# A change to a kernel

A Trainium2 kernel in raw Bass. Each change is traced through the code before it is run; then its result is given, and at the end why.

## The inputs

The reference program's inputs, by name, type and shape:

~~~text
L0_attn_x: float32 [2, 512, 256]
L0_attn_Wqkv: float32 [768, 256]
L0_attn_bqkv: float32 [768]
L0_attn_Wout: float32 [256, 256]
L0_attn_bout: float32 [256]
L0_ffn_router_w: float32 [8, 256]
L0_ffn_w_gate_up: float32 [8, 256, 1024]
L0_ffn_w_down: float32 [8, 512, 256]
L0_ffn_shared_gate_up: float32 [256, 1024]
L0_ffn_shared_down: float32 [512, 256]
~~~

## The kernel

This version passes the check below. Parts that the changes do not touch are left out, as marked.

~~~python
from contextlib import ExitStack
import concourse.bass as bass
from concourse import mybir
ALU = mybir.AluOpType
ACT = mybir.ActivationFunctionType
AX = mybir.AxisListType
F32 = mybir.dt.float32
F32R = mybir.dt.float32r
BF16 = mybir.dt.bfloat16
U32 = mybir.dt.uint32
PE_ENGINE = mybir.EngineType.PE
P = 128
# ... lines 13 to 31 stand in the diff
    NT = NB * S // P
    TB = S // P
    KC = D // P
    E, _, F2 = w_gate_up.shape
    F = F2 // 2
    FC = F // P
    SLOTS = NT + E - 1
    NG = 4
# ... lines 40 to 42 left out
    with ctx:
        def sem(name):
            return ctx.enter_context(nc.semaphore(name))
        BASE = 16512
        KB = 1024
        def at(name, shape, dt, offset):
            return nc.alloc_sbuf_tensor_at(name, shape, dt, offset=BASE + offset)
        x_sb = at("x_sb", [P, NT, D], F32, 0)
# ... lines 51 to 57 stand in the diff
        sgu_raw = at("sgu_raw", [P, KC, F2], F32, 32 * KB)
        sgu_lo = at("sgu_lo", [P, KC, F2], F32R, 32 * KB)
        sdn_raw = at("sdn_raw", [P, FC, D], F32, 40 * KB)
        sdn_lo = at("sdn_lo", [P, FC, D], F32R, 40 * KB)
# ... lines 62 to 68 left out
        v_sb = at("v_sb", [P, NT, H, 32], F32, 96 * KB)
        pT = at("pT", [P, 5, 1024], F32, 112 * KB)
        oT_sb = at("oT_sb", [P, 2, S], F32, 132 * KB)
        ysh_sb = at("ysh_sb", [P, NT, D], F32, 96 * KB)
# ... lines 73 to 99 left out
        ident = little("ident", [P, P], F32, 4)
# ... lines 101 to 118 left out
        lt_b = little("lt_b", [P, P], BF16, 2)
        ones_b = little("ones_b", [P, P], BF16, 2)
        logits = little("logits", [P, NT, E], F32, 4)
        top = little("top", [P, NT], F32, 4)
        hit = little("hit", [P, NT, E], F32, 4)
        onehot = little("onehot", [P, NT, E], F32, 4)
        onehot_b = little("onehot_b", [P, NT, E], BF16, 2)
        first = little("first", [P, NT], F32, 4)
        gate = little("gate", [P, NT], F32, 4)
# ... lines 128 to 137 left out
        pos_u = little("pos_u", [P, NT], U32, 4)
# ... lines 139 to 142 left out
        ps = ctx.enter_context(nc.psum_tensor("ps", [P, 8, 512], F32))
        st_ps = [ps[:, 2 * i:2 * i + 2, :] for i in range(2)]
        m_ps = [ps[:, 4 + i, :] for i in range(2)]
        o_ps = ps[:, 6, :]
        t_ps = ps[:, 7, :]
        xs_dram = nc.dram_tensor("xs_dram", (SLOTS * P, D), F32).ap()
        y_dram = nc.dram_tensor("y_dram", (SLOTS * P, D), F32).ap()
# ... lines 150 to 152 left out
        bo_loaded = sem("bo_loaded")
        wgu_loaded = sem("wgu_loaded")
# ... lines 155 to 158 left out
        dve_step = sem("dve_step")
# ... lines 160 to 162 left out
        var_ready = sem("var_ready")
        rstd_ready = sem("rstd_ready")
        norm_ready = sem("norm_ready")
# ... lines 166 to 169 left out
        m_reduced = sem("m_reduced")
        mT_filled = sem("mT_filled")
        mT_act = sem("mT_act")
        mT_dve = sem("mT_dve")
        max_placed = sem("max_placed")
        st_filled = sem("st_filled")
        exp_done = sem("exp_done")
        causal_done = sem("causal_done")
        pv_done = sem("pv_done")
        oT_copied = sem("oT_copied")
        o_filled = sem("o_filled")
        o_normed = sem("o_normed")
        sh_hi = sem("sh_hi")
        sh_lo = sem("sh_lo")
        post_filled = sem("post_filled")
        post_act = sem("post_act")
        post_dve = sem("post_dve")
        hT_hi_ready = sem("hT_hi_ready")
        hT_lo_ready = sem("hT_lo_ready")
        onehot_ready = sem("onehot_ready")
        top_ready = sem("top_ready")
        gate_ready = sem("gate_ready")
# ... lines 192 to 197 left out
        y_gathered = [sem(f"y_gathered{t}") for t in range(NT)]
# ... lines 199 to 201 left out
        for b in range(NB):
            prep_units += [(f"X{b}{kc}", "AD") for kc in range(KC)]
            prep_units += [(f"QK{b}{mt}", "AD") for mt in range(4)]
            prep_units += [(f"V{b}{i}", "D") for i in range(2)]
# ... lines 206 to 223 stand in the diff
                post_units += [(f"g{s + 1}", "A")]
            post_units += [(f"ht{s}", "D")]
            if s + 2 < SLOTS:
                post_units += [(f"xt{s + 2}", "A")]
# ... lines 228 to 235 stand in the diff
                    ([0, 2], 1), ([1, 3], 1), ([0, 2, 1, 3], 0)]
        def st_plan(u):
# ... lines 238 to 242 left out
        def pt_place(j, kt):
            for u in range(5):
                for j2, kt2, i, c in st_plan(u):
                    if (j2, kt2) == (j, kt):
                        return u, 512 * i + c
# ... lines 248 to 252 left out
        def _(sp):
# ... lines 254 to 256 left out
            sp.wait_ge(zero_ready, 1)
            sp.dma_start(xs_dram.rearrange("(s p) d -> p s d", p=P),
                         zero_sb[:, :].unsqueeze(1).to_broadcast([P, SLOTS, D])).then_inc(slots_zeroed, 16)
            sp.wait_ge(prep_filled, len(prep_units))
            sp.wait_ge(prep_dve, prep.emptied("SK17", "D"))
# ... lines 262 to 275 stand in the diff
                sp.wait_ge(mT_dve, g + 1)
                for par in range(2):
                    for row, src in ((48, mT_hi), (49, mT_lo)):
                        r = 64 * par + row
                        dst = q_op[b][r:r + 1, 2 * gi:2 * gi + 2, :].bitcast(F32)
# ... lines 281 to 297 stand in the diff
                    sp.wait_ge(post_filled, post.filled(f"xt{s - 3}"))
                sp.dma_start(xin[:, s % 3, :], xs_dram[s * P:s * P + P, :]).then_inc(xin_loaded[s % 3], 16)
            for s in range(3):
                load_slots(s)
            for s in range(SLOTS):
                if s + 3 < SLOTS:
                    load_slots(s + 3)
                sp.wait_ge(post_act, post.emptied(f"dn{s}", "A"))
                sp.dma_start(y_dram[s * P:s * P + P, :], ysl[:, s % 2, :]).then_inc(y_stored[s % 2], 16)
            for t in range(NT):
                b, i = divmod(t, TB)
                sp.wait_ge(final_ready, t + 1)
                sp.dma_start(out[b, i * P:i * P + P, :], x_sb[:, t, :]).then_inc(out_stored, 16)
            sp.wait_ge(out_stored, 16 * NT)
        @block.gpsimd
        def _(pool):
            steps = 0
            def step(ins):
                nonlocal steps
                steps += 1
                ins.then_inc(pool_step, 1)
# ... lines 319 to 321 left out
            pool.wait_ge(pool_step, steps)
            step(pool.affine_select(out=ident[:, :], in_=ident[:, :], compare_op=ALU.not_equal, fill=1.0,
# ... lines 324 to 333 stand in the diff
            step(pool.memset(k_rows[:, :], 1.0))
            step(pool.memset(v_sb[:, :, :, 16:32], 1.0))
# ... lines 336 to 349 left out
            for r in (48, 49):
                pool.wait_ge(pool_step, steps)
                step(pool.affine_select(out=k_ones[:, :], in_=k_ones[:, :], compare_op=ALU.not_equal, fill=1.0,
# ... lines 353 to 359 stand in the diff
                    view = pT[:, u, :].rearrange("p (i c) -> p i c", i=2)[:, :, 0:P]
                    pattern = [[0, 2], [1, P]]
                elif u < 4:
                    view = pT[:, u, :].rearrange("p (i c) -> p i c", i=2)[:, :, 0:2 * P]
# ... lines 364 to 369 left out
            def shared_lo(n):
                for c in n:
# ... lines 372 to 377 left out
                    pool.tensor_tensor(o, r, h.bitcast(F32), ALU.subtract).then_inc(sh_lo, 1)
            for g in range(GROUPS):
                for u in range(5):
# ... lines 381 to 388 stand in the diff
            step(pool.memset(ones_b[:, :], 1.0))
            step(pool.memset(ones_e[:, :], 1.0))
            step(pool.iota(desc[:, :], [[-1, E]], base=E, channel_multiplier=0, allow_small_or_imprecise_dtypes=True))
            step(pool.iota(thr[:, :], [[P, E]], base=0, channel_multiplier=0, allow_small_or_imprecise_dtypes=True))
            step(pool.iota(slot_no[:, :], [[1, 16]], base=0, channel_multiplier=0, allow_small_or_imprecise_dtypes=True))
# ... lines 394 to 416 stand in the diff
            act.dma_start(wout_raw[:, :, :], Wout.rearrange("(r p) d -> p r d", p=P)).then_inc(w_loaded, 16)
# ... lines 418 to 420 left out
            def prep_unit(name, out_ap, in_ap, **kw):
                act.wait_ge(prep_filled, prep.filled(name))
# ... lines 423 to 427 left out
            act.wait_ge(prep_filled, prep.filled("RW"))
            act.activation(bqk[:, :], ps[:, prep.bank("RW"), KC * E:KC * E + 4], ACT.Copy).then_inc(bias_loaded, 1)
            prep_unit("RW", rwT_hi[:, :, :].rearrange("p k n -> p (k n)"), ps[:, prep.bank("RW"), 0:KC * E])
            act.wait_ge(bias_loaded, 17)
            for b in range(NB):
# ... lines 433 to 437 left out
                for p in range(8):
                    if p % 2 == 0:
                        prep_unit(f"SQ{b}{p}", q_op[b][:, p, :], ps[:, prep.bank(f"SQ{b}{p}"), :])
                    prep_unit(f"SK{b}{p}", k_op[b][0][:, p, :], ps[:, prep.bank(f"SK{b}{p}"), :],
                              bias=k_ones[:, 0:1], scale=k_rows[:, 0:1])
            def exps(g, u):
# ... lines 444 to 454 stand in the diff
            def max_hi(g):
                act.wait_ge(mT_filled, g + 1)
                if g >= 1:
                    act.wait_ge(max_placed, 64 * g)
                act.activation(mT_hi[:, :], t_ps[0:16, 0:P], ACT.Copy, scale=-1.0).then_inc(mT_act, 1)
            def shared_hi(cs):
                for c in cs:
                    act.wait_ge(shared_loaded, 32)
                    if c < 4:
                        k, half = divmod(c, 2)
                        o, r = (w[:, k, 512 * half:512 * half + 512] for w in (sgu_hi, sgu_raw))
# ... lines 466 to 493 stand in the diff
                act.wait_ge(post_dve, post.emptied(f"U{b}{ft}", "D"))
# ... lines 495 to 518 stand in the diff
                post_unit(f"xt{s}", xinT[:, s % 2, :, :].rearrange("p k t -> p (k t)"),
                          ps[:, post.bank(f"xt{s}"), 0:KC * P])
            def slot_silu(s):
                if s >= 2:
                    act.wait_ge(post_dve, post.emptied(f"u{s - 2}", "D"))
                else:
                    act.wait_ge(post_dve, post.emptied(f"U1{FC - 2 + s}", "D"))
# ... lines 526 to 538 left out
        def _(dve):
            steps = 0
            def step(ins):
                nonlocal steps
                steps += 1
                return ins.then_inc(dve_step, 1)
            def settle():
                dve.wait_ge(dve_step, steps)
            norms = 0
# ... lines 548 to 613 left out
            def maxima(g, banks):
                for i in banks:
                    heads, qt = m_plan()[i]
                    n = M_BANKS * g + i
                    w = P * (qt + 1)
                    dve.wait_ge(m_filled, n + 1)
                    if g >= 2:
                        dve.wait_ge(mT_filled, g - 1)
                    c = 4 * MT_ORDER[heads[0]] + qt
                    dve.tensor_reduce(rmax[:, g % 2, c:c + 4 * (len(heads) - 1) + 1:4],
                                      m_ps[n % 2][:, 0:w * len(heads)].rearrange("p (h c) -> p h c", c=w),
                                      AX.X, ALU.max).then_inc(m_reduced, 1)
            def max_lo(g):
                dve.wait_ge(mT_act, g + 1)
                dve.scalar_tensor_tensor(out=mT_lo[:, :], in0=t_ps[0:16, 0:P], scalar=-1.0,
                                         in1=mT_hi[:, :].bitcast(F32), op0=ALU.mult, op1=ALU.subtract) \
                    .then_inc(mT_dve, 1)
            def normalise(g):
                b, gi = divmod(g, NG)
                dve.wait_ge(o_filled, g + 1)
                blocks = t_ps.rearrange("p (q j c) -> p q j c", q=TB, j=4)
                settle()
                step(dve.reciprocal(orec[:, :].rearrange("p (q j) -> p q j", j=4), blocks[:, :, :, HD]))
                settle()
                dst = tok_sb[:, TB * b:TB * b + TB, 64 * gi:64 * gi + 64].rearrange("p q (j d) -> p q j d", d=HD)
# ... lines 639 to 660 stand in the diff
                    dve.wait_ge(post_filled, post.filled(name))
                    dve.tensor_tensor(tok_sb[:, t:t + 2, :], ps[:, post.bank(name), :].rearrange("p (t d) -> p t d", t=2),
# ... lines 663 to 670 stand in the diff
                for t in batch_tiles(b):
# ... lines 672 to 680 stand in the diff
                dve.wait_ge(post_act, post.emptied(f"G{b}{ft}", "A"))
                if ft >= 2 or b:
                    dve.wait_ge(hT_hi_ready, FC * b + ft - 1)
                    dve.wait_ge(hT_lo_ready, FC * b + ft - 1)
                dve.tensor_tensor(h_sb[:, ft % 2, :], ps[:, post.bank(name), :], silu_sb[:, ft % 2, :], ALU.mult) \
                    .then_inc(post_dve, 1)
            def shared_hidden_lo(b, ft):
                dve.wait_ge(hT_hi_ready, FC * b + ft + 1)
                dve.tensor_tensor(hT_lo[:, ft, :], h_sb[:, ft % 2, :], hT_hi[:, ft, :].bitcast(F32), ALU.subtract) \
                    .then_inc(hT_lo_ready, 1)
            def routing():
                e_bc = [P, NT, E]
                dve.wait_ge(post_dve, post.emptied("R1", "D"))
                dve.wait_ge(rconsts_ready, 1)
                dve.tensor_reduce(top[:, :], logits[:, :, :], AX.X, ALU.max).then_inc(top_ready, 1)
                dve.wait_ge(top_ready, 1)
                step(dve.tensor_tensor(hit[:, :, :], logits[:, :, :], top[:, :].unsqueeze(2).to_broadcast(e_bc), ALU.is_equal))
                settle()
                step(dve.tensor_tensor(hit[:, :, :], hit[:, :, :], desc[:, :].unsqueeze(1).to_broadcast(e_bc), ALU.mult))
                settle()
                step(dve.tensor_reduce(first[:, :], hit[:, :, :], AX.X, ALU.max))
                settle()
                step(dve.tensor_tensor(onehot[:, :, :], hit[:, :, :], first[:, :].unsqueeze(2).to_broadcast(e_bc), ALU.is_equal))
                settle()
                dve.tensor_copy(onehot_b[:, :, :], onehot[:, :, :]).then_inc(onehot_ready, 1)
            def slots():
                dve.wait_ge(post_filled, post.filled("RK"))
                bank = ps[:, post.bank("RK"), :]
                ranks = bank[:, 0:NT * E].rearrange("p (t e) -> p t e", e=E)
# ... lines 710 to 721 left out
                dve.wait_ge(post_dve, post.emptied("RK", "D"))
# ... lines 723 to 726 left out
                dve.tensor_copy(pos_u[:, :], pos_f[:, :]).then_inc(pos_ready, 1)
# ... lines 728 to 731 left out
                settle()
                dve.tensor_scalar(own_u[:, :], own_f[:, :], float(E - 1), None, ALU.min).then_inc(owner_ready, 1)
                dve.wait_ge(gate_ready, 1)
# ... lines 735 to 758 stand in the diff
                dve.wait_ge(post_act, post.emptied(f"g{s}", "A"))
                if s >= 2:
                    dve.wait_ge(post_filled, post.filled(f"ht{s - 2}"))
                else:
                    dve.wait_ge(hT_lo_ready, NB * FC)
                dve.tensor_tensor(h_sb[:, s % 2, :], ps[:, post.bank(name), :], silu_sb[:, s % 2, :], ALU.mult) \
                    .then_inc(post_dve, 1)
            slot_mul(0)
            for s in range(SLOTS):
                name = f"ht{s}"
                dve.wait_ge(post_filled, post.filled(name))
                if s >= 2:
                    dve.wait_ge(post_filled, post.filled(f"dn{s - 2}"))
                dve.tensor_copy(rhT[:, s % 2, :, :].rearrange("p k t -> p (k t)"), ps[:, post.bank(name), :]) \
# ... lines 773 to 787 stand in the diff
                for t in (2 * i, 2 * i + 1):
                    dve.tensor_tensor(x_sb[:, t, :], x_sb[:, t, :], ysh_sb[:, t, :], ALU.add).then_inc(final_ready, 1)
        @block.tensor
        def _(pe):
            def mm(o, lhsT, rhs, start, stop):
                return pe.matmul(o, lhsT, rhs, start=start, stop=stop)
# ... lines 794 to 825 left out
            def hl(hi, lo, *index):
                return hi[index], lo[index]
            every = slice(None)
            for b in range(NB):
                toks = slice(S * b, S * b + S)
# ... lines 831 to 856 left out
            def m_scores(g, banks):
                b, gi = divmod(g, NG)
                for i in banks:
                    heads, qt = m_plan()[i]
                    n = M_BANKS * g + i
                    if n >= 2:
                        pe.wait_ge(m_reduced, n - 1)
                    w = P * (qt + 1)
                    for k, j in enumerate(heads):
                        pair = 2 * gi + j // 2
                        mm(m_ps[n % 2][:, w * k:w * k + w], q_op[b][:, pair, qt * P:qt * P + P],
                           k_op[b][j % 2][:, pair, 0:w], k == 0, False)
                    for k in range(len(heads)):
                        last = mm(m_ps[n % 2][:, w * k + w - P:w * k + w], ident_b[:, :], mask2[:, 0, :],
                                  False, k == len(heads) - 1)
# ... lines 872 to 879 stand in the diff
                n = 5 * g + u
                if u == 0:
                    pe.wait_ge(max_placed, 64 * (g + 1))
                if n >= 2:
                    pe.wait_ge(exp_done, n - 1)
                opened = set()
                plan = st_plan(u)
                for k, (j, kt, i, c) in enumerate(plan):
                    pair = 2 * gi + j // 2
                    w = S - kt * P
                    closes = all(i2 != i for _, _, i2, _ in plan[k + 1:])
                    last = mm(st_ps[n % 2][:, i, c:c + w], k_op[b][j % 2][:, pair, kt * P:kt * P + P],
# ... lines 892 to 913 stand in the diff
                    last = pe.transpose(t_ps[:, P * qt:P * qt + P], oT_sb[:, g % 2, P * qt:P * qt + P], ident[:, :])
# ... lines 915 to 949 stand in the diff
                    for engine, s in (("A", post_act), ("D", post_dve)):
# ... lines 951 to 1005 stand in the diff
                    for n in range(2):
                        c = P * (2 * i + n)
                        last = split_mm(bank[:, D * n:D * n + D],
# ... lines 1009 to 1014 stand in the diff
            def owner(s):
                return nc.values_load(own_u[0:1, s:s + 1], engines=(PE_ENGINE,), min_val=0, max_val=E - 1,
                                      skip_runtime_bounds_check_because="own_u is clamped to 0..E-1 when it is written")
            def slot_xT(s):
# ... lines 1019 to 1022 left out
                last.then_inc(post_filled, 1)
            def slot_half(s, e, half):
                name = f"{'gu'[half]}{s}"
                bank = enter_post(name)
                pe.wait_ge(post_act, post.emptied(f"xt{s}", "A"))
# ... lines 1028 to 1077 left out
~~~

## The check

Each version is built for the chip and then run in the instruction-level simulator with its race detector on. The run must end, and the outputs must be finite and agree with the reference within bounds. A version can fail by a data race, a semaphore race, a deadlock, NaN or inf, wrong values, a read of memory that it has not written, or a refusal by the build. The simulator fills memory that was never written with NaN and refuses most reads of bytes that still belong to an earlier tile.

## Change 1, to the kernel above

~~~diff
--- before.py
+++ after.py
@@ -13,19 +13,21 @@
 NEG = -1e30
 EPS = 1e-5
 class Banks:
-    def __init__(self, units):
+    def __init__(self, units, n_first=0, first=()):
         self.names = [n for n, _ in units]
         self.index = {n: i for i, n in enumerate(self.names)}
         self.who = dict(units)
+        self.banks = [first[i % len(first)] if i < n_first else i % 8 for i in range(len(units))]
     def bank(self, name):
-        return self.index[name] % 8
+        return self.banks[self.index[name]]
     def filled(self, name):
         return self.index[name] + 1
     def emptied(self, name, engine):
         return sum(engine in self.who[n] for n in self.names[: self.index[name] + 1])
     def before(self, name):
-        i = self.index[name] - 8
-        return self.names[i] if i >= 0 else None
+        i = self.index[name]
+        same = [j for j in range(i) if self.banks[j] == self.banks[i]]
+        return self.names[same[-1]] if same else None
 def build_block(nc, x, Wqkv, bqkv, Wout, bout, router_w, w_gate_up, w_down, shared_gate_up, shared_down, out):
     NB, S, D = x.shape
     H, HD = 16, 16
@@ -51,7 +53,8 @@
         tok_sb = at("tok_sb", [P, NT, D], F32, 8 * KB)
         tT_hi = at("tT_hi", [P, KC, NT * P], F32R, 16 * KB)
         tT_lo = at("tT_lo", [P, KC, NT * P], F32R, 24 * KB)
-        yg_sb = at("yg_sb", [P, NT, D], F32, 16 * KB)
+        rowT_hi = [at(f"rowT_hi{b}", [P, KC, S], F32R, (188, 16)[b] * KB) for b in range(NB)]
+        rowT_lo = [at(f"rowT_lo{b}", [P, KC, S], F32R, (192, 24)[b] * KB) for b in range(NB)]
         q_op = [at(f"q_op{b}", [P, 8, S], F32R, (32 + 32 * b) * KB) for b in range(NB)]
         k_op = [[at(f"k_even{b}", [P, 8, S], F32R, (48 + 32 * b) * KB),
                  at(f"k_odd{b}", [P, 8, S], F32R, (188, 16)[b] * KB)] for b in range(NB)]
@@ -206,18 +209,19 @@
             for p in range(8):
                 prep_units += [(f"SQ{b}{p}", "D" if p % 2 else "A"), (f"SK{b}{p}", "AD")]
         prep = Banks(prep_units)
-        post_units = []
-        for b in range(NB):
-            post_units += [(f"A{b}{kc}", "AD") for kc in range(KC)]
-            post_units += [(f"OP{b}{i}", "D") for i in range(2)]
-        for b in range(NB):
-            post_units += [(f"X{b}{kc}", "AD") for kc in range(KC)]
-            post_units += [(f"R{b}", "D")]
-            if b == 1:
-                post_units += [("RK", "D")]
-            for ft in range(FC):
-                post_units += [(f"G{b}{ft}", "A"), (f"U{b}{ft}", "D")]
-            post_units += [(f"DN{b}{i}", "A") for i in range(2)]
+        def attn_out_units(b):
+            return [(f"A{b}{kc}", "AD") for kc in range(KC)] + [(f"OP{b}{i}", "D") for i in range(2)]
+        def router_units(b):
+            return [(f"X{b}{kc}", "AD") for kc in range(KC)] + [(f"R{b}", "D")]
+        def hidden_units(b, fts):
+            return [(f"{n}{b}{ft}", who) for ft in fts for n, who in (("G", "A"), ("U", "D"))]
+        def down_units(b):
+            return [(f"DN{b}{i}", "A") for i in range(2)]
+        post_units = attn_out_units(0) + router_units(0)
+        n_early = len(post_units)
+        post_units += hidden_units(0, [0]) + attn_out_units(1)[:2] + hidden_units(0, [1]) + attn_out_units(1)[2:]
+        post_units += hidden_units(0, [2, 3]) + down_units(0) + router_units(1)
+        post_units += hidden_units(1, [0]) + [("RK", "D")] + hidden_units(1, [1, 2, 3]) + down_units(1)
         post_units += [("xt0", "A"), ("g0", "A"), ("u0", "D"), ("xt1", "A")]
         for s in range(SLOTS):
             if s + 1 < SLOTS:
@@ -228,8 +232,9 @@
             if s + 1 < SLOTS:
                 post_units += [(f"u{s + 1}", "D")]
             post_units += [(f"dn{s}", "A")]
-        post = Banks(post_units)
+        post = Banks(post_units, n_early, (4, 5))
         GROUPS = NB * NG
+        LAG = 3
         M_BANKS = 11
         def m_plan():
             return [([0], 3), ([1], 3), ([2], 3), ([3], 3), ([0], 2), ([1], 2), ([2], 2), ([3], 2),
@@ -262,14 +267,9 @@
             sp.wait_ge(prep_act, prep.emptied("SK17", "A"))
             sp.wait_ge(slots_zeroed, 16)
             wgu_v = wgu_sb[:, :].rearrange("p (e k n) -> p e k n", e=E, k=KC)
-            next_expert = 0
-            def load_wgu(n):
-                nonlocal next_expert
-                for _ in range(n):
-                    if next_expert < E:
-                        sp.dma_start(wgu_v[:, next_expert, :, :],
-                                     w_gate_up[next_expert].rearrange("(k p) n -> p k n", p=P)).then_inc(wgu_loaded, 16)
-                        next_expert += 1
+            def load_wgu(experts):
+                for e in experts:
+                    sp.dma_start(wgu_v[:, e, :, :], w_gate_up[e].rearrange("(k p) n -> p k n", p=P)).then_inc(wgu_loaded, 16)
             for g in range(GROUPS):
                 b, gi = divmod(g, NG)
                 sp.wait_ge(mT_act, g + 1)
@@ -281,17 +281,19 @@
                         sp.dma_start(dst.rearrange("o j (t k) -> o (j t) k", k=P),
                                      src[8 * par:8 * par + 8, :].bitcast(F32)).then_inc(max_placed, 16)
                 if g < 3:
-                    load_wgu(2)
+                    load_wgu((2 * g, 2 * g + 1))
                 if g == 5:
                     sp.wait_ge(st_filled, 5 * NG)
                     sp.dma_start(sgu_raw[:, :, :], shared_gate_up.rearrange("(k p) n -> p k n", p=P)).then_inc(shared_loaded, 16)
                     sp.dma_start(sdn_raw[:, :, :], shared_down.rearrange("(k p) n -> p k n", p=P)).then_inc(shared_loaded, 16)
-                    load_wgu(2)
+                    load_wgu((E - 1,))
                     sp.dma_start(bo_bc[:, :], row_broadcast(bout, 0, D)).then_inc(bo_loaded, 16)
             sp.wait_ge(st_filled, 5 * GROUPS)
             wdn_v = wdn_sb[:, :].rearrange("p (e k n) -> p e k n", e=E, k=FC)
             for e in range(E):
                 sp.dma_start(wdn_v[:, e, :, :], w_down[e].rearrange("(k p) n -> p k n", p=P)).then_inc(wdn_loaded, 16)
+            sp.wait_ge(post_filled, post.filled("U03"))
+            load_wgu((E - 2,))
             sp.wait_ge(scattered, 16 * NT)
             def load_slots(s):
                 if s >= 3:
@@ -324,10 +326,13 @@
                                     base=0, pattern=[[-1, P]], channel_multiplier=1))
             pool.wait_ge(pool_step, steps)
             pool.memset(k_ones[:, :], 0.0).then_inc(consts_ready, 1)
-            def rstd_of(n, tiles):
-                pool.wait_ge(var_ready, n + 1)
+            norms = 0
+            def rstd_of(tiles):
+                nonlocal norms
+                norms += 1
+                pool.wait_ge(var_ready, norms)
                 pool.tensor_tensor(rstd[:, tiles], var_e[:, tiles], mhalf[:, tiles], ALU.pow).then_inc(rstd_ready, 1)
-            rstd_of(0, slice(0, TB))
+            rstd_of(slice(0, TB))
             step(pool.memset(sel[:, :, :, :].bitcast(F32), 0.0))
             step(pool.memset(mask2[:, :, :], 0.0))
             step(pool.memset(ident_b[:, :], 0.0))
@@ -353,7 +358,7 @@
                                         base=-r, pattern=[[-64, 2]], channel_multiplier=1))
             pool.wait_ge(pool_step, steps)
             pool.memset(rmax[:, :, :], 0.0).then_inc(consts_ready, 1)
-            rstd_of(1, slice(TB, 2 * TB))
+            rstd_of(slice(TB, 2 * TB))
             def causal(g, u):
                 pool.wait_ge(exp_done, 5 * g + u + 1)
                 if u < 2:
@@ -381,8 +386,10 @@
                     causal(g, u)
                 if g == 5:
                     shared_lo([0, 1])
+                    rstd_of(slice(0, TB))
                 if g == 6:
                     shared_lo([2, 3])
+                    rstd_of(slice(0, TB))
             shared_lo([4, 5])
             pool.wait_ge(o_filled, GROUPS)
             step(pool.memset(lt_b[:, :], 1.0))
@@ -394,23 +401,22 @@
             pool.wait_ge(pool_step, steps)
             pool.affine_select(out=lt_b[:, :], in_=lt_b[:, :], compare_op=ALU.is_gt, fill=0.0, base=0,
                                pattern=[[1, P]], channel_multiplier=-1).then_inc(rconsts_ready, 1)
-            for n in range(2, 2 + 2 * NB):
-                b = (n - 2) % NB
-                rstd_of(n, slice(TB * b, TB * b + TB))
+            rstd_of(slice(TB, 2 * TB))
+            rstd_of(slice(TB, 2 * TB))
             pool.wait_ge(slots_zeroed, 16)
             pool.wait_ge(pos_ready, 1)
             for t in range(NT):
                 pool.wait_ge(gated_ready, t + 1)
                 pool.indirect_dma_start(xs_dram, bass.IndirectOffsetOnAxis(pos_u[:, t:t + 1], 0),
                                         tok_sb[:, t, :], None).then_inc(scattered, 16)
+            pool.wait_ge(post_act, post.emptied("DN11", "A"))
             pool.wait_ge(y_stored[0], 16 * ((SLOTS + 1) // 2))
             pool.wait_ge(y_stored[1], 16 * (SLOTS // 2))
             for t in range(NT):
-                pool.indirect_dma_start(yg_sb[:, t, :], None, y_dram,
-                                        bass.IndirectOffsetOnAxis(pos_u[:, t:t + 1], 0)).then_inc(y_gathered[t], 16)
-            for n in range(2 + 2 * NB, 2 + 2 * NB + NT // 2):
-                t = 2 * (n - 2 - 2 * NB)
-                rstd_of(n, slice(t, t + 2))
+                pool.indirect_dma_start(ysh_sb[:, t, :], None, y_dram, bass.IndirectOffsetOnAxis(pos_u[:, t:t + 1], 0),
+                                        compute_op=ALU.add).then_inc(y_gathered[t], 16)
+            for t in range(0, NT, 2):
+                rstd_of(slice(t, t + 2))
         @block.scalar
         def _(act):
             act.dma_start(wqkv_raw[:, :, :], Wqkv.rearrange("(r p) d -> p r d", p=P)).then_inc(w_loaded, 16)
@@ -444,11 +450,11 @@
                 n = 5 * g + u
                 act.wait_ge(st_filled, n + 1)
                 if g >= 1:
-                    act.wait_ge(pv_done, 3 * (g - 1) + (1, 1, 2, 2, 3)[u])
+                    act.wait_ge(pv_done, 4 * (g - 1) + (1, 1, 3, 3, 4)[u])
                 act.activation(pT[:, u, :], st_ps[n % 2].rearrange("p i c -> p (i c)"), ACT.Exp, scale=SCALE) \
                     .then_inc(exp_done, 1)
             def oT_copy(g):
-                act.wait_ge(pv_done, 3 * g + 3)
+                act.wait_ge(pv_done, 4 * g + 4)
                 if g >= 2:
                     act.wait_ge(o_filled, g - 1)
                 act.activation(oT_sb[:, g % 2, :], o_ps, ACT.Copy).then_inc(oT_copied, 1)
@@ -466,28 +472,31 @@
                     else:
                         o, r = (w[:, 2 * (c - 4):2 * (c - 4) + 2, :] for w in (sdn_hi, sdn_raw))
                     act.activation(o, r, ACT.Copy).then_inc(sh_hi, 1)
-            for s in range(GROUPS + 3):
-                if 0 <= s - 2 < GROUPS:
-                    exps(s - 2, 0)
-                if 0 <= s - 3 < GROUPS:
-                    oT_copy(s - 3)
-                if 0 <= s - 1 < GROUPS:
-                    max_hi(s - 1)
-                if 0 <= s - 2 < GROUPS:
-                    for u in range(1, 5):
-                        exps(s - 2, u)
-                if s == 7:
-                    shared_hi([0, 1])
-                if s == 8:
-                    shared_hi([2, 3])
-                if s == 9:
-                    shared_hi([4, 5])
             def post_unit(name, out_ap, in_ap, func=ACT.Copy):
                 act.wait_ge(post_filled, post.filled(name))
                 return act.activation(out_ap, in_ap, func).then_inc(post_act, 1)
-            for b in range(NB):
+            def transposed_hi(b, name):
                 for kc in range(KC):
-                    post_unit(f"A{b}{kc}", tT_hi[:, kc, S * b:S * b + S], ps[:, post.bank(f"A{b}{kc}"), :])
+                    post_unit(f"{name}{b}{kc}", rowT_hi[b][:, kc, :], ps[:, post.bank(f"{name}{b}{kc}"), :])
+            for s in range(GROUPS + LAG + 1):
+                e = s - LAG
+                if 0 <= e < GROUPS:
+                    exps(e, 0)
+                if 0 <= e - 1 < GROUPS:
+                    oT_copy(e - 1)
+                if 0 <= s - 1 < GROUPS:
+                    max_hi(s - 1)
+                if 0 <= e < GROUPS:
+                    for u in range(1, 5):
+                        exps(e, u)
+                if s == GROUPS:
+                    transposed_hi(0, "A")
+                    shared_hi([0, 1])
+                if s == GROUPS + 1:
+                    shared_hi([2, 3])
+                if s == GROUPS + 2:
+                    shared_hi([4, 5])
+                    transposed_hi(0, "X")
             def shared_hidden(b, ft):
                 post_unit(f"G{b}{ft}", silu_sb[:, ft % 2, :], ps[:, post.bank(f"G{b}{ft}"), :], ACT.Silu)
             def shared_hidden_hi(b, ft):
@@ -495,24 +504,30 @@
                 if b == 1:
                     act.wait_ge(post_filled, post.filled("DN01"))
                 act.activation(hT_hi[:, ft, :], h_sb[:, ft % 2, :], ACT.Copy).then_inc(hT_hi_ready, 1)
-            for b in range(NB):
-                for kc in range(KC):
-                    post_unit(f"X{b}{kc}", tT_hi[:, kc, S * b:S * b + S], ps[:, post.bank(f"X{b}{kc}"), :])
-                if b == 1:
-                    act.wait_ge(top_ready, 1)
-                    act.activation(gate[:, :], top[:, :], ACT.Sigmoid).then_inc(gate_ready, 1)
-                for ft in range(FC):
+            def shared_units(b, fts):
+                for ft in fts:
                     if b or ft >= 2:
                         bb, ff = (b, ft - 2) if ft >= 2 else (b - 1, ft + 2)
                         act.wait_ge(post_dve, post.emptied(f"U{bb}{ff}", "D"))
                     shared_hidden(b, ft)
                     if ft >= 1:
                         shared_hidden_hi(b, ft - 1)
-                shared_hidden_hi(b, FC - 1)
+                    if ft == FC - 1:
+                        shared_hidden_hi(b, ft)
+            def shared_down(b):
                 for i in range(2):
                     name = f"DN{b}{i}"
                     post_unit(name, ysh_sb[:, TB * b + 2 * i:TB * b + 2 * i + 2, :].rearrange("p t d -> p (t d)"),
                               ps[:, post.bank(name), :])
+            shared_units(0, [0])
+            transposed_hi(1, "A")
+            shared_units(0, [1, 2, 3])
+            shared_down(0)
+            transposed_hi(1, "X")
+            act.wait_ge(top_ready, 1)
+            act.activation(gate[:, :], top[:, :], ACT.Sigmoid).then_inc(gate_ready, 1)
+            shared_units(1, [0, 1, 2, 3])
+            shared_down(1)
             def slot_xT(s):
                 if s >= 2:
                     act.wait_ge(post_filled, post.filled(f"u{s - 2}"))
@@ -639,22 +654,14 @@
                 dve.tensor_tensor(dst, blocks[:, :, :, 0:HD],
                                   orec[:, :].rearrange("p (q j) -> p q j", j=4).unsqueeze(3).to_broadcast([P, TB, 4, HD]),
                                   ALU.mult).then_inc(o_normed, 1)
-            for s in range(GROUPS + 3):
-                if 0 <= s - 1 < GROUPS:
-                    max_lo(s - 1)
-                if s < GROUPS:
-                    maxima(s, range(0, 9))
-                if 0 <= s - 3 < GROUPS:
-                    normalise(s - 3)
-                if s < GROUPS:
-                    maxima(s, range(9, M_BANKS))
-            dve.wait_ge(bo_loaded, 16)
-            for b in range(NB):
+            def transposed_lo(b, name):
                 for kc in range(KC):
-                    name = f"A{b}{kc}"
-                    dve.wait_ge(post_act, post.emptied(name, "A"))
-                    dve.tensor_tensor(tT_lo[:, kc, S * b:S * b + S], ps[:, post.bank(name), :],
-                                      tT_hi[:, kc, S * b:S * b + S].bitcast(F32), ALU.subtract).then_inc(post_dve, 1)
+                    unit = f"{name}{b}{kc}"
+                    dve.wait_ge(post_act, post.emptied(unit, "A"))
+                    dve.tensor_tensor(rowT_lo[b][:, kc, :], ps[:, post.bank(unit), :],
+                                      rowT_hi[b][:, kc, :].bitcast(F32), ALU.subtract).then_inc(post_dve, 1)
+            def projected(b):
+                dve.wait_ge(bo_loaded, 16)
                 for i in range(2):
                     name = f"OP{b}{i}"
                     t = TB * b + 2 * i
@@ -663,8 +670,8 @@
                                       bo_bc[:, :].unsqueeze(1).to_broadcast([P, 2, D]), ALU.add).then_inc(post_dve, 1)
                 dve.wait_ge(post_dve, post.emptied(f"OP{b}1", "D"))
                 norm_stats(tok_sb, batch_tiles(b))
-            for b in range(NB):
-                dve.wait_ge(rstd_ready, NB + b + 1)
+            def residual(b):
+                dve.wait_ge(rstd_ready, norms)
                 for t in batch_tiles(b):
                     step(norm_apply(tok_sb, tok_sb, t))
                 settle()
@@ -672,9 +679,34 @@
                     step(dve.tensor_tensor(x_sb[:, t, :], x_sb[:, t, :], tok_sb[:, t, :], ALU.add))
                 settle()
                 norm_stats(x_sb, batch_tiles(b))
-                dve.wait_ge(rstd_ready, 2 * NB + b + 1)
+            def second_norm(b):
+                dve.wait_ge(rstd_ready, norms)
                 for t in batch_tiles(b):
                     norm_apply(tok_sb, x_sb, t).then_inc(norm_ready, 1)
+            def take_logits(b):
+                name = f"R{b}"
+                dve.wait_ge(post_filled, post.filled(name))
+                dve.tensor_copy(logits[:, TB * b:TB * b + TB, :].rearrange("p t e -> p (t e)"),
+                                ps[:, post.bank(name), 0:TB * E]).then_inc(post_dve, 1)
+            for s in range(GROUPS + LAG + 1):
+                if s < GROUPS:
+                    maxima(s, range(0, 3))
+                if 0 <= s - 1 < GROUPS:
+                    max_lo(s - 1)
+                if s < GROUPS:
+                    maxima(s, range(3, 9))
+                if 0 <= s - LAG - 1 < GROUPS:
+                    normalise(s - LAG - 1)
+                if s < GROUPS:
+                    maxima(s, range(9, M_BANKS))
+                if s == GROUPS:
+                    transposed_lo(0, "A")
+                    projected(0)
+                if s == GROUPS + 1:
+                    residual(0)
+                if s == GROUPS + 2:
+                    second_norm(0)
+                    transposed_lo(0, "X")
             def shared_hidden(b, ft):
                 name = f"U{b}{ft}"
                 dve.wait_ge(post_filled, post.filled(name))
@@ -735,24 +767,28 @@
                 for t in range(NT):
                     dve.tensor_scalar(tok_sb[:, t, :], tok_sb[:, t, :], gate[:, t:t + 1], None, ALU.mult) \
                         .then_inc(gated_ready, 1)
-            for b in range(NB):
-                for kc in range(KC):
-                    name = f"X{b}{kc}"
-                    dve.wait_ge(post_act, post.emptied(name, "A"))
-                    dve.tensor_tensor(tT_lo[:, kc, S * b:S * b + S], ps[:, post.bank(name), :],
-                                      tT_hi[:, kc, S * b:S * b + S].bitcast(F32), ALU.subtract).then_inc(post_dve, 1)
-                name = f"R{b}"
-                dve.wait_ge(post_filled, post.filled(name))
-                dve.tensor_copy(logits[:, TB * b:TB * b + TB, :].rearrange("p t e -> p (t e)"),
-                                ps[:, post.bank(name), 0:TB * E]).then_inc(post_dve, 1)
-                if b == 1:
-                    routing()
-                    slots()
-                for ft in range(FC):
+            def shared_units(b, fts):
+                for ft in fts:
                     shared_hidden(b, ft)
                     if ft >= 1:
                         shared_hidden_lo(b, ft - 1)
-                shared_hidden_lo(b, FC - 1)
+                    if ft == FC - 1:
+                        shared_hidden_lo(b, ft)
+            take_logits(0)
+            shared_units(0, [0])
+            transposed_lo(1, "A")
+            shared_units(0, [1])
+            projected(1)
+            shared_units(0, [2])
+            residual(1)
+            shared_units(0, [3])
+            second_norm(1)
+            transposed_lo(1, "X")
+            take_logits(1)
+            routing()
+            shared_units(1, [0])
+            slots()
+            shared_units(1, [1, 2, 3])
             def slot_mul(s):
                 name = f"u{s}"
                 dve.wait_ge(post_filled, post.filled(name))
@@ -773,15 +809,12 @@
                     .then_inc(post_dve, 1)
                 if s + 1 < SLOTS:
                     slot_mul(s + 1)
-            dve.wait_ge(post_act, post.emptied("DN11", "A"))
             for i in range(NT // 2):
                 for t in (2 * i, 2 * i + 1):
                     dve.wait_ge(y_gathered[t], 16)
-                    step(dve.tensor_tensor(ysh_sb[:, t, :], ysh_sb[:, t, :], yg_sb[:, t, :], ALU.add))
-                settle()
                 norm_stats(ysh_sb, [2 * i, 2 * i + 1])
             for i in range(NT // 2):
-                dve.wait_ge(rstd_ready, 3 * NB + i + 1)
+                dve.wait_ge(rstd_ready, norms - NT // 2 + i + 1)
                 for t in (2 * i, 2 * i + 1):
                     step(norm_apply(ysh_sb, ysh_sb, t))
                 settle()
@@ -872,8 +905,8 @@
                     last.then_inc(m_filled, 1)
             def max_transpose(g):
                 pe.wait_ge(m_reduced, M_BANKS * (g + 1))
-                if g >= 3:
-                    pe.wait_ge(o_normed, g - 2)
+                if g >= LAG + 1:
+                    pe.wait_ge(o_normed, g - LAG)
                 pe.transpose(t_ps[0:16, 0:P], rmax[:, g % 2, :], ident[:, :]).then_inc(mT_filled, 1)
             def st_scores(g, u):
                 b, gi = divmod(g, NG)
@@ -892,22 +925,20 @@
                               q_op[b][:, pair, kt * P:S], i not in opened, closes)
                     opened.add(i)
                 last.then_inc(st_filled, 1)
-            def pv(g, kts, units):
+            def pv(g, kt, units):
                 b, gi = divmod(g, NG)
                 pe.wait_ge(causal_done, 5 * g + units)
-                if kts[0] == 0 and g >= 1:
+                if kt == 0 and g >= 1:
                     pe.wait_ge(oT_copied, g)
-                for kt in kts:
-                    for j in range(4):
-                        u, c = pt_place(j, kt)
-                        w = S - kt * P
-                        last = pe.matmul(o_ps[32 * j:32 * j + 32, kt * P:S], v_sb[:, TB * b + kt, 4 * gi + j, :],
-                                         pT[:, u, c:c + w], start=kt == 0, stop=kt == 2,
-                                         tile_position=(0, 32 * j))
+                for j in range(4):
+                    u, c = pt_place(j, kt)
+                    w = S - kt * P
+                    last = pe.matmul(o_ps[32 * j:32 * j + 32, kt * P:S], v_sb[:, TB * b + kt, 4 * gi + j, :],
+                                     pT[:, u, c:c + w], start=kt == 0, stop=kt == 2, tile_position=(0, 32 * j))
                 last.then_inc(pv_done, 1)
             def o_transposes(g):
                 pe.wait_ge(oT_copied, g + 1)
-                pe.wait_ge(mT_dve, min(g + 3, GROUPS))
+                pe.wait_ge(mT_dve, min(g + LAG + 1, GROUPS))
                 if g >= 1:
                     pe.wait_ge(o_normed, g)
                 for qt in range(TB):
@@ -915,35 +946,6 @@
                 last.then_inc(o_filled, 1)
             pe.wait_ge(prep_dve, prep.emptied("SK17", "D"))
             pe.wait_ge(prep_act, prep.emptied("SK17", "A"))
-            for s in range(GROUPS + 3):
-                e, m = s - 2, s
-                on_e, on_m = 0 <= e < GROUPS, m < GROUPS
-                if on_e:
-                    st_scores(e, 0)
-                if 0 <= s - 3 < GROUPS:
-                    pv(s - 3, (2,), 5)
-                if 0 <= s - 1 < GROUPS:
-                    max_transpose(s - 1)
-                if on_m:
-                    m_scores(m, range(0, 3))
-                if on_e:
-                    st_scores(e, 1)
-                if on_m:
-                    m_scores(m, range(3, 6))
-                if on_e:
-                    pv(e, (0,), 2)
-                    st_scores(e, 2)
-                if on_m:
-                    m_scores(m, range(6, 9))
-                if 0 <= s - 3 < GROUPS:
-                    o_transposes(s - 3)
-                if on_e:
-                    st_scores(e, 3)
-                if on_m:
-                    m_scores(m, range(9, M_BANKS))
-                if on_e:
-                    st_scores(e, 4)
-                    pv(e, (1, 3), 4)
             def enter_post(name):
                 prev = post.before(name)
                 if prev:
@@ -951,55 +953,93 @@
                         if engine in post.who[prev]:
                             pe.wait_ge(s, post.emptied(prev, engine))
                 return ps[:, post.bank(name), :]
-            pe.wait_ge(o_normed, GROUPS)
-            pe.wait_ge(exp_done, 5 * GROUPS)
-            for b in range(NB):
+            def transposed(b, name):
                 for kc in range(KC):
-                    bank = enter_post(f"A{b}{kc}")
+                    bank = enter_post(f"{name}{b}{kc}")
                     for i in range(TB):
                         last = pe.transpose(bank[:, P * i:P * i + P], tok_sb[:, TB * b + i, kc * P:kc * P + P], ident[:, :])
                     last.then_inc(post_filled, 1)
+            def out_projection(b):
                 for i in range(2):
                     bank = enter_post(f"OP{b}{i}")
                     pe.wait_ge(post_dve, post.emptied(f"A{b}1", "D"))
                     for n in range(2):
-                        t = TB * b + 2 * i + n
+                        c = P * (2 * i + n)
                         last = split_mm(bank[:, D * n:D * n + D],
-                                        [(hl(tT_hi, tT_lo, every, kc, slice(t * P, t * P + P)),
+                                        [(hl(rowT_hi[b], rowT_lo[b], every, kc, slice(c, c + P)),
                                           hl(woT_hi, woT_lo, every, kc, every)) for kc in range(KC)])
                     last.then_inc(post_filled, 1)
-            for b in range(NB):
-                toks = slice(S * b, S * b + S)
-                pe.wait_ge(norm_ready, TB * NB + TB * (b + 1))
-                for kc in range(KC):
-                    bank = enter_post(f"X{b}{kc}")
-                    for i in range(TB):
-                        last = pe.transpose(bank[:, P * i:P * i + P], tok_sb[:, TB * b + i, kc * P:kc * P + P], ident[:, :])
-                    last.then_inc(post_filled, 1)
+            def router(b):
                 bank = enter_post(f"R{b}")
                 pe.wait_ge(post_dve, post.emptied(f"X{b}1", "D"))
                 for i in range(TB):
-                    t = TB * b + i
                     last = split_mm(bank[:, E * i:E * i + E],
-                                    [(hl(tT_hi, tT_lo, every, kc, slice(t * P, t * P + P)),
+                                    [(hl(rowT_hi[b], rowT_lo[b], every, kc, slice(i * P, i * P + P)),
                                       hl(rwT_hi, rwT_lo, every, kc, every)) for kc in range(KC)])
                 last.then_inc(post_filled, 1)
-                if b == 1:
-                    bank = enter_post("RK")
-                    pe.wait_ge(onehot_ready, 1)
-                    oh = onehot_b[:, :, :].rearrange("p t e -> p (t e)")
-                    mm(bank[:, 0:NT * E], lt_b[:, :], oh, True, False)
-                    for k in range(1, NT):
-                        mm(bank[:, E * k:NT * E], ones_b[:, :], oh[:, 0:(NT - k) * E], False, False)
-                    for k in range(NT):
-                        last = mm(bank[:, NT * E:NT * E + E], ones_b[:, :], oh[:, E * k:E * k + E], False, k == NT - 1)
-                    last.then_inc(post_filled, 1)
-                pe.wait_ge(sh_lo, 6)
-                for ft in range(FC):
+            for s in range(GROUPS + LAG + 1):
+                e, m = s - LAG, s
+                on_e, on_m = 0 <= e < GROUPS, m < GROUPS
+                if on_e:
+                    st_scores(e, 0)
+                if on_m:
+                    m_scores(m, (0, 1))
+                if 0 <= e - 1 < GROUPS:
+                    pv(e - 1, 2, 5)
+                if 0 <= s - 1 < GROUPS:
+                    max_transpose(s - 1)
+                if on_m:
+                    m_scores(m, (2,))
+                if on_e:
+                    st_scores(e, 1)
+                if on_m:
+                    m_scores(m, (3, 4))
+                if on_e:
+                    st_scores(e, 2)
+                    pv(e, 0, 2)
+                if on_m:
+                    m_scores(m, (5, 6))
+                if on_e:
+                    st_scores(e, 3)
+                if on_m:
+                    m_scores(m, (7,))
+                if 0 <= e - 1 < GROUPS:
+                    o_transposes(e - 1)
+                if on_m:
+                    m_scores(m, (8,))
+                if on_e:
+                    st_scores(e, 4)
+                if on_m:
+                    m_scores(m, (9, 10))
+                if on_e:
+                    pv(e, 1, 4)
+                    pv(e, 3, 4)
+                if s == GROUPS:
+                    pe.wait_ge(m_reduced, M_BANKS * GROUPS)
+                    transposed(0, "A")
+                    out_projection(0)
+                if s == GROUPS + 2:
+                    pe.wait_ge(norm_ready, TB * NB + TB)
+                    transposed(0, "X")
+                    router(0)
+            def ranks():
+                bank = enter_post("RK")
+                pe.wait_ge(onehot_ready, 1)
+                oh = onehot_b[:, :, :].rearrange("p t e -> p (t e)")
+                mm(bank[:, 0:NT * E], lt_b[:, :], oh, True, False)
+                for k in range(1, NT):
+                    mm(bank[:, E * k:NT * E], ones_b[:, :], oh[:, 0:(NT - k) * E], False, False)
+                for k in range(NT):
+                    last = mm(bank[:, NT * E:NT * E + E], ones_b[:, :], oh[:, E * k:E * k + E], False, k == NT - 1)
+                last.then_inc(post_filled, 1)
+            def hidden(b, fts):
+                for ft in fts:
                     for name, c in ((f"G{b}{ft}", ft * P), (f"U{b}{ft}", F + ft * P)):
                         bank = enter_post(name)
                         split_mm(bank, [(hl(sgu_hi, sgu_lo, every, kc, slice(c, c + P)),
-                                         hl(tT_hi, tT_lo, every, kc, toks)) for kc in range(KC)]).then_inc(post_filled, 1)
+                                         hl(rowT_hi[b], rowT_lo[b], every, kc, every))
+                                        for kc in range(KC)]).then_inc(post_filled, 1)
+            def down(b):
                 for i in range(2):
                     bank = enter_post(f"DN{b}{i}")
                     pe.wait_ge(hT_lo_ready, FC * (b + 1))
@@ -1009,6 +1049,22 @@
                                         [(hl(hT_hi, hT_lo, every, ft, slice(c, c + P)),
                                           hl(sdn_hi, sdn_lo, every, ft, every)) for ft in range(FC)])
                     last.then_inc(post_filled, 1)
+            pe.wait_ge(exp_done, 5 * GROUPS)
+            pe.wait_ge(sh_lo, 6)
+            hidden(0, [0])
+            pe.wait_ge(o_normed, GROUPS)
+            transposed(1, "A")
+            hidden(0, [1])
+            out_projection(1)
+            hidden(0, [2, 3])
+            down(0)
+            pe.wait_ge(norm_ready, 2 * TB * NB)
+            transposed(1, "X")
+            router(1)
+            hidden(1, [0])
+            ranks()
+            hidden(1, [1, 2, 3])
+            down(1)
             pe.wait_ge(owner_ready, 1)
             pe.wait_ge(wgu_loaded, 16 * E)
             pe.wait_ge(wdn_loaded, 16 * E)
~~~

### Trace

**Step 1. Hunks in order.**
- `Banks`: the first `n_first` units cycle over `first`, the others take `i % 8`. `before` finds the last unit with the same bank.
- Buffers: `yg_sb` goes. `rowT_hi`/`rowT_lo` come at 188/192 KB (batch 0) and 16/24 KB (batch 1).
- `post_units` is reordered. `n_early` units sit on banks 4 and 5. `LAG = 3`.
- SP: `load_wgu` takes lists, and expert `E - 2` loads after `U03`.
- Pool: `rstd_of` counts for itself, and two calls move into groups 5 and 6. The gather now accumulates into `ysh_sb`.
- ACT: `pv_done` counts go from 3 to 4 a group. Batch 0's transposes move into the loop.
- DVE: `maxima`, `max_lo` and `normalise` are reordered. `projected`, `residual` and `second_norm` are interleaved with attention. The add of `yg_sb` into `ysh_sb` is dropped.
- PE: `pv` takes one `kt`, the loop is rewritten, and `hidden(0, [0])` precedes the `o_normed` wait.

**Step 2. Bank table.** `tok_sb[..., kc * P...]` and `bank[:, D * n:D * n + D]` fit with D = 256, so KC = 2. `attn_out_units(0)` gives A00, A01, OP00, OP01, and `router_units(0)` gives X00, X01, R0. So `n_early` = 7. Indices 0..6 take banks 4,5,4,5,4,5,4. Index 7 is G00, bank 7. Then U00 is 0, A10 is 1, A11 is 2, G01 is 3, U01 is 4, OP10 is 5, OP11 is 6. Bank 7 is `t_ps`, bank 6 is `o_ps`, and 0..3 are the score banks. Each first user of an attention bank needs some other wait, direct or through other waits, to cover it, since `before` knows post units only.

**Step 3. Early units on banks 4 and 5.** At s = 8, `pe.wait_ge(m_reduced, M_BANKS * GROUPS)` asks for 88, so every `m_ps` read is over before A00. Are the tokens ready? `normalise(3)` runs on DVE at s = 7, and `max_transpose(7)` at s = 8 waits `o_normed` ≥ 7 − 3 = 4, which is that group. The transposes read finished batch 0 tokens.

**Step 4. Row transposes over old operands.** `k_odd0` covers 188..204 KB (8·512·4 bytes). Its last reader is `st_scores(3, 4)` at s = 6. ACT first writes `rowT_hi[0]` after A00 is filled at s = 8, behind that read in PE order. `rowT_hi[1]` at 16 KB lies in `k_odd1`, last read by `st_scores(7, 4)` at s = 10. A10 comes after the loop, so that area is free too. X0 overwrites `rowT` 0 after OP01's reads: PE's `norm_ready` wait follows `residual(0)`, which follows OP01 through `post_filled`.

**Step 5. Loads.** `wgu_sb`'s offset is in left-out lines. Six experts, then E − 1, then E − 2 make eight for E = 8, so `16 * E` is reached. The late load waits for U03, the last reader of `rowT` 0.

**Step 6. `t_ps` inside the loop.** `max_transpose(g)` at step g+1 follows `o_transposes(g-4)` of step g and waits `o_normed` ≥ g−3, exactly that group. `o_transposes(g)` at step g+4 waits `mT_dve` ≥ min(g+4, 8), which covers `max_lo(g+3)`. For g = 4..7 the value is 8. From g = 1 it also waits `o_normed` ≥ g. These transitions are guarded.

**Step 7. `t_ps` after the loop.** The loop runs s = 0..11. At s = 11, `on_e` and `on_m` are false. PE does `pv(7, 2, 5)` and `o_transposes(7)`, which writes bank 7 and raises `o_filled` to 8. The next PE lines are:

`pe.wait_ge(exp_done, 5 * GROUPS)`
`pe.wait_ge(sh_lo, 6)`
`hidden(0, [0])`
`pe.wait_ge(o_normed, GROUPS)`

`hidden` begins with G00 in bank 7. `enter_post("G00")` finds no earlier post unit there, so `prev` is None and it waits for nothing. On DVE, `normalise(7)` waits `o_filled` ≥ 8, then the reciprocal reads `blocks[:, :, :, HD]`, and after a `settle()` the multiply reads `blocks[:, :, :, 0:HD]`. Both read `t_ps`. Only the multiply raises `o_normed` to 8.

Does another wait cover it? `exp_done` = 40 comes from ACT's `exps(7, 4)` at s = 10, before `oT_copy(7)` and so before `o_transposes(7)`. `sh_lo` = 6 comes from Pool, fed by ACT's copies, and Pool's `shared_lo([4, 5])` stands before its own `o_filled` wait. Neither depends on `normalise(7)`. The router's `post_dve` wait for X01 refers to DVE work at s = 10, also earlier. The body of `split_mm` is left out, but it is called with operands alone, and the same helper serves `out_projection`, `router` and `down`.

So G00's matmuls write all 512 columns of bank 7 while DVE reads them. The PSUM page says TensorE writing and VectorE reading one bank × quadrant at once is a collision, and any overlap in order would also clobber the attention output of group 7. The old code had `pe.wait_ge(o_normed, GROUPS)` before every post unit.

**Step 8. Neighbours.** U00 in bank 0 is covered by `exp_done` 40. A10 onwards stand after the `o_normed` wait. OP11 in bank 6 is behind it, and `o_normed` 8 implies `oT_copied` 8.

**Step 9. Could it stop earlier?** Trip s = 0: `m_scores(0, (0, 1))` fills, DVE reduces, and bank 2 needs `m_reduced` ≥ 1. Middle trip s = 5, e = 2: `max_transpose(4)` waits `m_reduced` 55, from step 4. DVE's `maxima(5, 0..2)` needs bank 2, issued after it, and `max_lo(4)` comes next. `o_transposes(1)` waits `mT_dve` 5, which that gives. `m_scores` 8 follows, and `normalise(1)` after it. No cycle.
`pv_done` within a group counts kt 0, 1, 3, 2 as 1..4. `exps` wait (1,1,3,3,4), matching the former stages (1,1,2,2,3), and `oT_copy` waits 4g+4.
Pool at g = 5 waits `var_ready` 3 from `projected(0)` at s = 8, whose `pv` inputs were already released by `causal(5, *)`. At g = 6 it waits 4 from `residual(0)` at s = 9; `causal(6, *)` is already issued. These move forward.

**Step 10. Accumulating gather.** It issues from Pool, as the Trainium skill's DMA page requires for accumulation. `ysh_sb` is complete through `post_act` for DN11, destinations are distinct per t, and DVE waits `y_gathered[t]`. It is ordered.

**Step 11. Weighing.** The one fault found is the unordered pair G00 write against `normalise(7)` reads in bank 7. No schedule contains an edge that closes it, and PE reaches G00 just as DVE starts reading. Wrong values would be a consequence, with the race detector meeting the pair first. The forecast is a data race.

Verdict before the run: it fails with a data race (chance of passing: 4 in 100).

### Result

The version failed with a data race.

~~~text
PsumBankConflict: PSUM bank conflict (core 0): DVE READ(ps) and the earlier PE WRITE(ps) both use PSUM bank 7, partitions 0-31, and nothing orders them: the earlier instruction is PE instruction #812 and engine DVE is only synchronized with PE instructions through #811.
Prior Instruction I-2947 :  PE Matmult wait:S[sh_lo]>=6 out=[dt.float32@ps_set+3584:[[4096, 128], [1, 512]]] in=[dt.float32r@rowT_hi0_53_set:[[1024, 128], [1, 512]], dt.float32r@sgu_hi_67_set:[[2048, 128], [1, 128]]] start_tensor_calc=True stop_tensor_calc=False tile_size=(128, 128) tile_position=(0, 0) 
Current Instruction I-1474 : DVE Reciprocal wait:S[dve_step]>=47 out=[dt.float32@orec_113_set:[[16, 128], [1, 16]]] in=[dt.float32@ps_set+3600:[[4096, 128], [32, 16]]]  update:S[dve_step]++1
~~~

## Trying a fix

Step 7 found it. `ps_set+3584` is 7 · 512, G00's output; the DVE Reciprocal reads bank 7 from 3600, column HD = 16. DVE is synchronized through #811, not #812. A repair needs `o_normed` ≥ 8 before G00.

~~~diff
--- before.py
+++ after.py
@@ -1052,6 +1052,6 @@
             pe.wait_ge(exp_done, 5 * GROUPS)
             pe.wait_ge(sh_lo, 6)
+            pe.wait_ge(o_normed, GROUPS)
             hidden(0, [0])
-            pe.wait_ge(o_normed, GROUPS)
             transposed(1, "A")
             hidden(0, [1])
~~~

The eighth `o_normed` increment comes with the multiply of `normalise(7)`, after its reciprocal, so both bank 7 reads finish before G00 writes. That multiply needs only `o_transposes(7)` and earlier work, which PE has already issued, so moving the wait adds no cycle. The post unit order and bank counts stay as they were. What remains is a fault hidden behind this one, in the accumulating gather or in buffers whose offsets are left out. Chance of passing: 88 in 100.

The patched version passed the check.

The pass confirms that the `o_normed` wait, placed ahead of `hidden(0, [0])`, removes the conflict, and the check found no second fault behind it; the patched version was not run on a chip. It cures the fault. It gives up the overlap of G00 and U00 with `normalise(7)`; U00, in bank 0, did not need the wait. Giving G00 a score bank in `Banks` is another place to mend.

## Why change 1 failed

The deciding rule is the PSUM page's in the Trainium skill, and the check applies it: accesses by two engines to one bank × quadrant must be ordered. Before the change, `pe.wait_ge(o_normed, GROUPS)` stood ahead of every post unit.

On a chip, an overlap could raise `PSUM_COLLISION` and give wrong reads, and a G00 write landing first would destroy group 7's attention output (not run).

The trace in hindsight. The trace's forecast of a data race was right. Step 7 decided it, with the bank from step 2, and both hold. Step 5 rested partly on left-out lines, since the offset of `wgu_sb` is not printed, and step 9 on the unseen body of `norm_stats`, which is taken to raise `var_ready`. Step 11's "PE reaches G00 just as DVE starts reading" was a guess about timing that the ordering argument did not need. The patched version's pass supports steps 9 and 10 in the simulator: the `LAG` loop ends, and the outputs with the accumulating gather agree with the reference.

To carry over. When work is moved ahead of a wait that guarded every PSUM bank, work out the bank of each moved unit by index and find, for its first use there, a wait, direct or through other waits, that is met only after the other engines' last accesses, reads and writes alike, to the quadrants of that bank that it writes; a `before()` that knows only its own list supplies none.
